# A change to a kernel

A Trainium2 kernel in raw Bass. Each change is traced through the code before it is run; then its result is given, and at the end why.

## The inputs

The reference program's inputs, by name, type and shape:

~~~text
x: float32 [4, 256, 256]
ctx_512: float32 [4, 256, 64]
L0_attn_W_DKV_w: float32 [64, 256]
L0_attn_W_DKV_b: float32 [64]
L0_attn_W_UK_w: float32 [2048, 64]
L0_attn_W_UK_b: float32 [2048]
L0_attn_W_UV_w: float32 [2048, 64]
L0_attn_W_UV_b: float32 [2048]
L0_attn_W_KR_w: float32 [64, 128]
L0_attn_W_KR_b: float32 [64]
L0_attn_W_DQ_w: float32 [192, 256]
L0_attn_W_DQ_b: float32 [192]
L0_attn_W_UQ_w: float32 [2048, 192]
L0_attn_W_UQ_b: float32 [2048]
L0_attn_W_QR_w: float32 [64, 128]
L0_attn_W_QR_b: float32 [64]
L0_attn_W_O_w: float32 [256, 2048]
L0_attn_W_O_b: float32 [256]
L0_xattn_W_k: float32 [64, 64]
L0_xattn_b_k: float32 [64]
L0_xattn_ln_gamma: float32 [256]
L0_xattn_ln_beta: float32 [256]
L0_ffn_w_router: float32 [256]
L0_ffn_wq: float32 [256, 2048]
L0_ffn_bq: float32 [2048]
L0_ffn_wk: float32 [256, 1024]
L0_ffn_bk: float32 [1024]
L0_ffn_wv: float32 [256, 1024]
L0_ffn_bv: float32 [1024]
L0_ffn_wo: float32 [2048, 256]
L0_ffn_w_gate: float32 [256, 1024]
L0_ffn_w_up: float32 [256, 1024]
L0_ffn_w_down: float32 [1024, 256]
L0_ffn_ln1_w: float32 [256]
L0_ffn_ln2_w: float32 [256]
L1_attn_w_qkv: float32 [768, 256]
L1_attn_b_qkv: float32 [768]
L1_attn_w_out: float32 [256, 256]
L1_attn_b_out: float32 [256]
L1_xattn_Wq: float32 [256, 256]
L1_xattn_Wkv_expand: float32 [512, 64]
L1_xattn_Wout: float32 [256, 256]
L1_ffn_gate_weight: float32 [28, 256]
L1_ffn_w_gate: float32 [28, 256, 176]
L1_ffn_w_up: float32 [28, 256, 176]
L1_ffn_w_down: float32 [28, 176, 256]
~~~

## The kernel

This version passes the check below. Parts that the changes do not touch are left out, as marked.

~~~python
import itertools
from collections import namedtuple
from contextlib import ExitStack
import numpy as np
import concourse.bass as bass
from concourse import mybir
F32 = mybir.dt.float32
BF16 = mybir.dt.bfloat16
F32R = mybir.dt.float32r
ALU = mybir.AluOpType
ACT = mybir.ActivationFunctionType
X = mybir.AxisListType.X
# ... lines 13 to 17 left out
RATIO = 1.0
# ... lines 19 to 22 left out
class Chain:
    def __init__(self, sem):
        self.sem, self.n = sem, 0
    def mark(self, ins):
        ins.then_inc(self.sem, 1)
        self.n += 1
class Plan:
    def __init__(self):
        self.seq, self.fills = [], {}
        self.k, self.f = [0] * 8, [0] * 8
    def add(self, name, *args, banks=(), told=True):
        self.seq.append((name, args))
        mine = []
        for b in banks:
            mine.append((b, self.k[b], self.f[b]))
            self.k[b] += 1
            self.f[b] += told
        self.fills[(name, *args)] = mine
def pair_banks(i):
    return ((2, 3), (4, 5))[i % 2] if i < 16 else (6, 7)
def segments(c):
    r0, r1 = c * 128, min(c * 128 + 128, 28 * 176)
    cuts = [r0] + [r for r in range(0, r1, 176) if r > r0] + [r1]
# ... lines 46 to 48 left out
def plan():
    p = Plan()
    add = p.add
# ... lines 52 to 86 left out
    for _ in latents(0, [0, 1, 2, 3, 4, 5]):
# ... lines 88 to 91 left out
    for _ in offsets(0, 3):
# ... lines 93 to 98 left out
    for k in range(-2, NP + 4):
# ... lines 100 to 103 left out
        if 4 <= k:
            if (k - 4) % 8 == 0:
                add("OP0", (k - 4) // 8, banks=[7], told=False)
# ... lines 107 to 132 left out
    for i, n in enumerate([4, 5, 0, 1, 2, 3, 6, 7]):
# ... lines 134 to 136 left out
    for i, h0 in enumerate([16, 20, 0, 4, 8, 12]):
# ... lines 138 to 140 left out
    for g in range(4):
        add("fN", g)
    for g in range(4):
        add("fT", g, banks=[(7, 6, 0, 1)[g]])
    for g in range(4):
        add("fO", g, banks=[bank[g + 1]])
    add("fW", banks=[7])
    add("rms2", banks=[1])
    for hf in range(2):
        add("gu", hf, banks=[2 + 2 * hf, 3 + 2 * hf])
    add("ld_l1")
    add("down", banks=[6])
    add("rest", 1)
    for b in range(4):
        add("put", b, banks=[(0, 2, 3, 4)[b]])
        if b == 0:
            add("l1_stat", 0, 2)
    add("l1_xh", 0, 2)
    add("l1_init")
    add("l1_stat", 2, 8)
# ... lines 161 to 214 stand in the diff
        for g in range(3):
            add("x_kv", b, g, banks=[6])
            yield
    def x_pre(b):
        bk = late_bank(b)
        add("xp_stat", b)
        yield
        add("xp_xh", b)
        yield
        add("xp_tr", b, banks=[bk])
        yield
        add("xp_q", b, 0, banks=[bk])
        yield
        add("xp_q", b, 1, banks=[bk])
        preq.add(b)
        yield
    def x_end(b):
        bk = late_bank(b)
        add("xe_t", b, 0, banks=[bk])
        yield
# ... lines 235 to 255 left out
    def l1x(bs, extra_):
        pairs = [(b, p) for b in bs for p in range(8)]
        asked = []
        def extra():
            if extra_ and next(extra_[0], "end") == "end":
                extra_.pop(0)
        def ask():
            for b in bs:
                if b not in asked and b in x3:
                    asked.append(b)
                    extra_.append(x_pre(b))
        for n in range(len(pairs) + 2):
            if n < len(pairs):
                b, p = pairs[n]
                while b not in preq:
                    ask()
                    extra()
                    yield
            if n >= 2:
                b, p = pairs[n - 2]
                add("xpv", 8 * b + p, banks=pair_banks(8 * b + p)[:1])
                done(b, p, extra_)
                yield
            if 1 <= n <= len(pairs):
                b, p = pairs[n - 1]
                add("xt", 8 * b + p, banks=pair_banks(8 * b + p))
                yield
                if extra_:
                    extra()
                    yield
            if n < len(pairs):
                b, p = pairs[n]
                add("xs", 8 * b + p, banks=pair_banks(8 * b + p))
                if p >= 2:
                    ask()
            yield
            if extra_:
                extra()
                yield
    def l1x_late(bs, extra_):
        for b in bs:
            yield from x_pre(b)
            for p in range(8):
# ... lines 299 to 301 left out
                if extra_ and next(extra_[0], "end") == "end":
                    extra_.pop(0)
# ... lines 304 to 306 left out
                if extra_ and next(extra_[0], "end") == "end":
                    extra_.pop(0)
                yield
                add("xpv", i, banks=pair_banks(i)[:1])
                done(b, p, extra_)
                yield
    def done(b, p, extra_):
        if p == 7:
            if b + 2 < 4:
                extra_.append(x_kv(b + 2))
            extra_.append(x_end(b))
            extra_.append(router(b))
    def moe(hf):
        n0 = hf * NCH
        for c in range(NCH + LAG):
# ... lines 322 to 329 left out
            if c >= LAG:
                n = n0 + c - LAG
                if n == n0:
                    add("y0", hf, banks=[2, 3], told=False)
                add("dn", n)
                if n == n0 + NCH - 1:
                    add("out", hf)
            yield
    def drive(main, side, ratio):
        due = 0.0
        for _ in main:
            due += ratio
            while side is not None and due >= 1.0:
                due -= 1.0
                if next(side, "end") == "end":
                    side = None
        return side
    side = None
    for t in range(8):
        add("l1_tr", t, banks=[2 + t % 4])
        if t == 1:
            side = l1a(0, 8)
            next(side)
    kv = [x_kv(0), x_kv(1)]
    while 0 not in x3:
        next(side)
# ... lines 356 to 362 stand in the diff
        if next(extra_[0], "end") == "end":
            extra_.pop(0)
    add("cw0")
    add("split", 0)
    def second():
        yield from l1x_late((2, 3), extra_)
        while extra_:
            yield from extra_.pop(0)
    side = drive(moe(0), second(), RATIO)
    for _ in side or ():
        pass
    drive(moe(1), None, 0)
    return p
def program(nc, D):
    ctx = ExitStack()
    with ctx:
        P = plan()
        sems = {}
        def sem(name):
            if name not in sems:
                sems[name] = ctx.enter_context(nc.semaphore(name))
            return sems[name]
# ... lines 385 to 388 left out
        full = [sem(f"bank{i}_full") for i in range(8)]
        free = [sem(f"bank{i}_free") for i in range(8)]
        def fills(name, *args):
            return [Fill(B[b], full[b], free[b], k, f) for b, k, f in P.fills[(name, *args)]]
# ... lines 393 to 398 left out
        ident = sb("ident", [128, 128])
# ... lines 400 to 410 left out
        def view(R, off, *shape, parts=128):
# ... lines 412 to 415 left out
            elif len(shape) == 3:
# ... lines 417 to 450 left out
        w1q = fg[:, 0:1536].rearrange("p (a b) -> p a b", a=2)
        b1q = fg[:, 1536:2304]
# ... lines 453 to 465 left out
        Pr = [c2(2, 256) for _ in range(4)]
        Pr += [SelT[:, 4 * i:4 * i + 4, :].rearrange("p a b -> p (a b)").rearrange("p (q k) -> p q k", q=2) for i in range(2)]
        PT = [c2(2, 256) for _ in range(4)]
        bo2 = c2(512, parts=1)
        mx = [c2(2, 2) for _ in range(2)]
        mts = [c2(2, 2) for _ in range(2)]
        nb = [c2(2, 2) for _ in range(2)]
        rsum = [c2(2, 2) for _ in range(2)]
        rc = [c2(2, 2) for _ in range(2)]
# ... lines 475 to 478 left out
        z = [c3(256) for _ in range(2)]
        eX = [c3(256) for _ in range(2)]
# ... lines 481 to 523 left out
        mxf = sb("mxf", [128, 3, 16])
        scf = scz[:, :, :].rearrange("p a b -> p (a b)")
        tmp = Pf.rearrange("p a b -> p (a b)")
        r1_at = r1_base
        def over_r1(name, *shape):
            nonlocal r1_at
            t = nc.alloc_sbuf_tensor_at(name, [128, *shape], F32R, offset=r1_at)
            r1_at += 4 * int(np.prod(shape))
            assert r1_at <= r1_base + 4 * 9248
            return t
        xTh = [over_r1("xTh", 2, 512)]
        xTl = [over_r1("xTl", 2, 512)]
        xTh.append(nc.alloc_sbuf_tensor_at("xTh1", [128, 2, 512], F32R, offset=bqkv_base))
        xTl.append(nc.alloc_sbuf_tensor_at("xTl1", [128, 2, 512], F32R, offset=bqkv_base + 4096))
        hh_ = [over_r1(f"hh{i}", 512) for i in range(3)]
        hl_ = [over_r1(f"hl{i}", 512) for i in range(3)]
        uh_ = [over_r1(f"uh{i}", 512) for i in range(2)]
        ul_ = [over_r1(f"ul{i}", 512) for i in range(2)]
        dh_ = [over_r1(f"dh{i}", 256) for i in range(4)]
        dl_ = [over_r1(f"dl{i}", 256) for i in range(4)]
        c2 = Carve(R2, 13120)
# ... lines 545 to 551 stand in the diff
        ms = [c2(16) for _ in range(2)]
        oaT = [c2(2, 128) for _ in range(2)]
        zin = [c2(2, 256) for _ in range(2)]
        qT_ = [c2(4, 256) for _ in range(2)]
        kT_ = [c2(4, 256) for _ in range(2)]
        va = [c2(2, 16, 17) for _ in range(2)]
        Px = [c2(2, 3, 128) for _ in range(2)]
        PTx = [c2(2, 3, 128) for _ in range(2)]
        OxT = [c2(4, 256), view(fwd_, 1024, 4, 256)]
        Ox = view(fwd_, 0, 2, 256)
        OTx = view(fwd_, 512, 2, 256)
        mxx = [c2(8) for _ in range(2)]
        rcx = c2(2, 16)
        negx = sb("negx3", [128, 3, 128], BF16)
        p30 = [c2(30) for _ in range(2)]
        r30 = [c2(30) for _ in range(2)]
        m8b = [c2(8) for _ in range(2)]
        rr = [c2(4) for _ in range(2)]
        cwr = [c2(28) for _ in range(2)]
        cwT = fg[0:28, 3840:4096]
        cwb = [xh[:, 4 + 2 * i:6 + 2 * i, :].rearrange("p a b -> p (a b)") for i in range(2)]
# ... lines 573 to 576 left out
        ring = [c2(768) for _ in range(NR)]
        thb = [gb[:, :, :].rearrange("p a b -> p (a b)"), sb("thb", [128, 512])[:, :]]
        SH = [128, 4, 16, 16]
        def pv4(buf, i, order):
            v = buf[:, i * 1024:(i + 1) * 1024]
            if order == "hgd":
                return v.rearrange("p (h g d) -> p h g d", g=16, d=16)
            return v.rearrange("p (g h d) -> p g h d", h=16, d=16)
        block = ctx.enter_context(nc.Block())
        @block.sync
        def _(e):
            def load(group, out, name):
                e.dma_start(out, D[name]).then_inc(sem("d_" + group), 16)
            load("i", ident[:, :], "ident")
# ... lines 591 to 624 left out
            def ld_l1():
                u = fills("gu", 1)[1]
                e.wait_ge(u.full, u.f + 1)
                for name, dst in (("w1q", w1q), ("b1q", b1q), ("w1o", w1o), ("b1o", b1o), ("xv", xv), ("xo", xo)):
# ... lines 629 to 631 left out
            def l1_init():
                for n in range(NR):
                    fetch(n)
            def sums(t, half):
                if half == 0:
                    return
                b, c = divmod(t, 2)
                u = fill("sum", t, 0)
# ... lines 640 to 642 left out
                if c == 1:
                    src = D["scr"][b].rearrange("(q h) (m l) d -> (h m) q (l d)", q=2, l=16)
                    if b >= 2:
                        u = fill("ao_t", b - 2)
# ... lines 647 to 654 left out
            def weights(n):
                hf, c = divmod(n, NCH)
                for r0, r1, ex in segments(c):
                    src = D["cwd"][ex:ex + 1, hf * 512:hf * 512 + 512].to_broadcast([r1 - r0, 512])
                    e.dma_start(cwb[n % 2][r0:r1, :], src).then_inc(sem(f"cwb{n % 2}"), 16)
# ... lines 660 to 675 left out
            def out(hf):
                for q in range(2):
                    t0 = 4 * hf + 2 * q
                    u = fills("y0", hf)[q]
                    e.wait_ge(u.free, u.k + 1)
                    e.dma_start(D["outv"][:, t0:t0 + 2, :], x[:, t0:t0 + 2, :]).then_inc(sem("d_out"), 16)
            mine = {"ld_wqkv": ld_wqkv, "ld_bqkv": ld_bqkv, "ld_fgu": ld_fgu, "rest": rest, "ld_l1": ld_l1,
                    "l1_init": l1_init, "sum": sums, "rt_c": rt_c, "cw0": cw0, "up1": up1, "split": split,
# ... lines 684 to 689 left out
        def _(e):
            def mm(out, l, r, start, stop):
                return e.matmul(out, l, r, start=start, stop=stop, skip_group_check=True)
# ... lines 693 to 696 left out
            def tr(out, a, idt=None):
                return e.transpose(out, a, ident[:, :] if idt is None else idt)
            def room(u):
                if u.k:
                    e.wait_ge(u.free, u.k)
# ... lines 702 to 886 left out
            def pick():
                u0, u1, u2 = fills("pick")
                for c in range(2):
                    a = mm(u0.t[0:4, c * 128:c * 128 + 128], scf[:, 5 * c:5 * c + 34:11], ident[:, :], True, True)
                a.then_inc(u0.full, 1)
                e.wait_ge(sem("mask"), 1)
                for c in range(2):
                    a = tr(u1.t[:, c * 4:c * 4 + 4], wk4[:, c * 128:c * 128 + 128], ident[0:4, 0:4])
                a.then_inc(u1.full, 1)
                e.wait_ge(u1.free, u1.k + 1)
# ... lines 897 to 899 left out
            def gather():
                u3, u4, u5, u6, u7 = fills("gather")
# ... lines 902 to 912 left out
                for u, hf in ((u6, 0), (u7, 1)):
# ... lines 914 to 943 left out
            def fS(g):
# ... lines 945 to 949 left out
                for i, h0 in enumerate([16, 20, 0, 4, 8, 12][:g + 3]):
# ... lines 951 to 1004 left out
                        g = fills("gu", m // 4)[1]
                        e.wait_ge(g.free, g.k + 1)
                    a = mm(u.t[:, 0:256], hT[:, m, :], fwd[:, m, :], m == 0, m == 7)
                a.then_inc(u.full, 1)
            def put(b):
                u = fill("put", b)
                room(u)
                for c in range(2):
                    a = mm(u.t[:, c * 256:c * 256 + 256], SelT[:, 2 * b + c, :], xs1, True, True)
                a.then_inc(u.full, 1)
            def l1_tr(t):
                u = fill("l1_tr", t)
                e.wait_ge(sem("xh_l1"), t + 1)
                room(u)
                for c in range(2):
                    a = tr(u.t[:, c * 128:(c + 1) * 128], xh[:, t, c * 128:(c + 1) * 128])
                a.then_inc(u.full, 1)
            def a_mm(t):
                u1, u7 = fills("a_mm", t)
                l = fill("l1_tr", t)
                xs_ = [xT[:, k, t * 128:t * 128 + 128] for k in range(2)]
# ... lines 1026 to 1051 stand in the diff
                e.wait_ge(sem(f"scrr{b}"), 16)
                room(u)
                for q in range(2):
                    for c in range(2):
                        a = tr(u.t[:, (2 * q + c) * 128:(2 * q + c) * 128 + 128], zin[b % 2][:, q, c * 128:c * 128 + 128])
                a.then_inc(u.full, 1)
            def ao_m(b):
                u = fill("ao_m", b)
                room(u)
                for q in range(2):
                    for k in range(2):
                        a = mm(u.t[:, q * 256:q * 256 + 256], oaT[q][:, k, :], w1o[:, k, :], k == 0, k == 1)
                a.then_inc(u.full, 1)
            def x_kv(b, g):
                u = fill("x_kv", b, g)
                if b == 0 and g == 0:
                    e.wait_ge(sem("d_l"), 48)
                room(u)
                for cc in range(2):
                    if g < 2:
                        a = mm(u.t[:, cc * 256:cc * 256 + 256], xk[:, 2 * g + cc, :], ctxT[0:64, b * 256:b * 256 + 256], True, True)
# ... lines 1073 to 1214 left out
            mine = {"lat_tr": lat_tr, "lat_mm": lat_mm, "lat_ckn": lat_ckn, "M": M, "ts": offsets, "U": Uw, "bo": bias_o,
# ... lines 1216 to 1218 left out
                    "rms2": lambda: rms(2), "gu": gu, "down": down, "put": put, "l1_tr": l1_tr, "a_mm": a_mm, "sum": sums,
                    "ao_t": ao_t, "ao_m": ao_m, "x_kv": x_kv, "xp_tr": xp_tr, "xp_q": xp_q, "xs": x_s, "xt": x_t,
# ... lines 1221 to 1226 left out
        def _(e):
# ... lines 1228 to 1230 left out
            def again():
                e.wait_ge(own.sem, own.n)
            def stat(t, src, to, into, var, add):
                own.mark(e.bn_stats(to, src))
                again()
                own.mark(e.bn_aggr(into, to))
                again()
                lns.mark(add(var))
# ... lines 1239 to 1243 left out
            def ln_xh(tiles, name, slots=8):
                for t in tiles:
                    e.wait_ge(sem("rstd"), at_[t])
                    e.tensor_scalar(xh[:, t % slots, :], x[:, t, :], mv[:, t, 0:1], rs[:, t:t + 1], ALU.subtract,
                                    ALU.mult).then_inc(sem(name), 1)
# ... lines 1249 to 1267 left out
            def lat_ckn(hf):
                u = fill("lat_ckn", hf)
                e.wait_ge(u.full, u.f + 1)
                e.tensor_tensor(ckn[:, 4 * hf:4 * hf + 4, 0:64], u.t[:, 0:256].rearrange("p (t c) -> p t c", c=64),
                                bkvb.rearrange("p (o c) -> p o c", o=1).to_broadcast([128, 4, 64]),
# ... lines 1273 to 1284 left out
            def QVe(k):
# ... lines 1286 to 1288 left out
                if j < NP:
# ... lines 1290 to 1292 left out
                    own.mark(e.tensor_copy(q[0][:, :], u.t[:, 0:256]))
                kq = own.n
                if i >= 0:
                    if i >= 2:
                        e.wait_ge(sem("OP"), i - 1)
                    own.mark(e.tensor_copy(o[0][:, :], u.t[:, 256:512]))
# ... lines 1299 to 1301 left out
                if i >= 0:
                    again()
                    a = e.tensor_tensor(o[1][:, :], u.t[:, 256:512], o[0][:, :], ALU.subtract)
                a.then_inc(u.free, 1)
            def S(j):
# ... lines 1307 to 1312 left out
                for hh in range(2):
                    e.wait_ge(us[hh].full, us[hh].f + 1)
                    tv = ts[:, 2 * b:2 * b + 2, 2 * p + hh]
                    own.mark(e.tensor_reduce(mx[s][:, :, hh], us[hh].t[:, :].rearrange("p (q k) -> p q k", q=2), X, ALU.max))
                    again()
                    own.mark(e.scalar_tensor_tensor(out=mts[s][:, :, hh], in0=mx[s][:, :, hh], scalar=SA, in1=tv,
                                                    op0=ALU.mult, op1=ALU.add))
# ... lines 1320 to 1322 left out
                    again()
# ... lines 1324 to 1344 left out
            def x0_bn(b):
                u = fill("x0_sim", b)
                e.wait_ge(u.full, u.f + 1)
                for ic in range(2):
                    t = 2 * b + ic
                    stat(t, u.t[:, ic * 256:ic * 256 + 256], sx[:, t, :], mvx[:, t, :], rx[:, t, 0:1],
                         lambda v, t=t: e.tensor_scalar(v, mvx[:, t, 1:2], 1.0 / 256.0, 1e-6, ALU.mult, ALU.add))
                    at_["x", t] = lns.n
            def x0_z(b):
                u = fill("x0_sim", b)
                for ic in range(2):
                    t = 2 * b + ic
                    e.wait_ge(sem("rstd"), at_["x", t])
                    own.mark(e.tensor_scalar(rx[:, t, 1:2], rx[:, t, 1:2], 1.0 / 16.0, None, ALU.mult))
                    again()
                    a = e.tensor_scalar(z[ic], u.t[:, ic * 256:ic * 256 + 256], mvx[:, t, 0:1], rx[:, t, 1:2],
                                        ALU.subtract, ALU.mult)
                    if ic == 0:
                        own.mark(a)
                    else:
                        a.then_inc(u.free, 1)
            def x0_gb(b):
                u = fill("x0_sim", b)
                for ic in range(2):
                    if ic == 0:
                        again()
                    else:
                        e.wait_ge(u.free, u.k + 1)
                    own.mark(e.tensor_tensor(z[ic], z[ic], gb[:, 0, :], ALU.mult))
                    again()
                    own.mark(e.tensor_tensor(z[ic], z[ic], gb[:, 1, :], ALU.add))
            def x0_exp(b):
                again()
                for ic in range(2):
                    e.tensor_reduce(rx[:, 2 * b + ic, 2:3], z[ic], X, ALU.max, negate=True).then_inc(sem("x0_max"), 1)
            def x0_add(b):
                for ic in range(2):
                    t = 2 * b + ic
                    e.wait_ge(sem("x0_exp"), t + 1)
                    own.mark(e.reciprocal(rx[:, t, 3:4], rx[:, t, 3:4]))
                    again()
                    own.mark(e.scalar_tensor_tensor(out=x[:, t, :], in0=eX[ic], scalar=rx[:, t, 3:4], in1=x[:, t, :],
                                                    op0=ALU.mult, op1=ALU.add))
            def x0_stat2(b):
                again()
# ... lines 1390 to 1392 left out
            def x0_sc(b):
                for ic in range(2):
# ... lines 1395 to 1398 left out
                    elif ic == 0:
                        e.wait_ge(own.sem, at_["sc"])
                    else:
                        again()
                    own.mark(e.tensor_tensor_reduce(junk, xh[:, t, :], wrb, 1.0, 0.0, ALU.mult, ALU.add,
# ... lines 1404 to 1409 left out
            def pick():
                u0, u1, u2 = fills("pick")
# ... lines 1412 to 1415 left out
                for r in range(4):
                    if r:
                        again()
                    own.mark(e.max(m8[:, :], wk4))
                    again()
                    own.mark(e.match_replace(wk4, m8[:, :], wk4, -3.0e38))
                again()
                e.tensor_scalar(wk4, wk4, -3.0e38, None, ALU.is_equal).then_inc(sem("mask"), 1)
                e.wait_ge(u1.full, u1.f + 1)
                e.tensor_copy(mT[:, :, :], u1.t[:, 0:8].rearrange("p (c b) -> p c b", c=2)).then_inc(u1.free, 1)
                e.wait_ge(u1.free, u1.k + 1)
                e.wait_ge(u2.full, u2.f + 1)
                for b in range(4):
                    a = e.scalar_tensor_tensor(out=cT[:, :, b], in0=u2.t[:, b:8:4], scalar=float(32 * b), in1=mT[:, :, b],
                                               op0=ALU.add, op1=ALU.mult)
                    if b < 3:
                        own.mark(a)
# ... lines 1433 to 1441 left out
            def rms(k):
# ... lines 1443 to 1445 left out
                e.tensor_scalar(sm[:, col:col + 1], sm[:, col:col + 1], 1.0 / 256.0, 1e-6, ALU.mult,
                                ALU.add).then_inc(sem("ms"), 1)
                e.wait_ge(sem("rms_g"), k)
                e.tensor_scalar(xn, src, sm[:, col:col + 1], None, ALU.mult).then_inc(sem("xn"), 1)
                e.wait_ge(u.full, u.f + 1)
                for c in range(2):
                    a = e.tensor_scalar(nT[:, c, :], u.t[:, c * 128:c * 128 + 128], cols[:, ln_col + c:ln_col + c + 1],
                                        None, ALU.mult)
                a.then_inc(u.free, 1)
            def rms1():
# ... lines 1456 to 1460 left out
                own.mark(e.tensor_scalar(sm[:, 2:3], sm[:, 1:2], 0.5, 0.5, ALU.mult, ALU.add))
# ... lines 1462 to 1468 left out
            def rot(i, h0):
# ... lines 1470 to 1475 left out
                cb = cs[:, 0:64].rearrange("p (o d) -> p o d", o=1).to_broadcast([128, 4, 64])
                sb_ = cs[:, 64:128].rearrange("p (o d) -> p o d", o=1).to_broadcast([128, 4, 64])
# ... lines 1478 to 1486 left out
                e.tensor_tensor(r1_, q1_, cb, ALU.mult)
                own.mark(e.tensor_tensor(ta, q2_, sb_, ALU.mult))
                k1 = own.n
                e.tensor_tensor(r2_, q2_, cb, ALU.mult)
                own.mark(e.tensor_tensor(tb, q1_, sb_, ALU.mult))
                e.wait_ge(own.sem, k1)
                e.tensor_tensor(r1_, r1_, ta, ALU.subtract)
                again()
                e.tensor_tensor(r2_, r2_, tb, ALU.add).then_inc(sem("rot_v"), 1)
            def fS(g):
# ... lines 1497 to 1499 left out
                own.mark(e.tensor_reduce(mxf[:, 0, 4 * g:4 * g + 4], sv, X, ALU.max))
                again()
                e.tensor_scalar(mxf[:, 1, 4 * g:4 * g + 4], mxf[:, 0, 4 * g:4 * g + 4], -SF, None,
                                ALU.mult).then_inc(sem("fmax"), 1)
            def fN(g):
                u = fill("fS", g)
                e.wait_ge(u.free, u.k + 1)
                own.mark(e.reciprocal(mxf[:, 2, 4 * g:4 * g + 4], mxf[:, 2, 4 * g:4 * g + 4]))
                again()
                rb = mxf[:, 2, 4 * g:4 * g + 4].rearrange("p (g o) -> p g o", o=1).to_broadcast([128, 4, 128])
                e.tensor_tensor(Pf[:, 4 * g:4 * g + 4, :], Pf[:, 4 * g:4 * g + 4, :], rb, ALU.mult).then_inc(sem("Pf"), 1)
# ... lines 1511 to 1519 left out
            def gu(hf):
# ... lines 1521 to 1523 left out
                e.scalar_tensor_tensor(out=th, in0=th, scalar=1.0, in1=g.t[:, :], op0=ALU.add, op1=ALU.mult).then_inc(g.free, 1)
                e.wait_ge(v.full, v.f + 1)
                e.wait_ge(g.free, g.k + 1)
                e.scalar_tensor_tensor(out=hT[:, 4 * hf:4 * hf + 4, :].rearrange("p a b -> p (a b)"), in0=th, scalar=0.5,
                                       in1=v.t[:, :], op0=ALU.mult, op1=ALU.mult).then_inc(v.free, 1)
            def down():
                u, w = fill("down"), fill("fW")
                e.wait_ge(w.free, w.k + 1)
                own.mark(e.tensor_tensor(xs1, xs1, xs, ALU.subtract))
                e.wait_ge(u.full, u.f + 1)
                again()
                e.tensor_tensor(xs1, u.t[:, 0:256], xs1, ALU.add).then_inc(u.free, 1)
                e.wait_ge(u.free, u.k + 1)
                own.mark(e.tensor_scalar(xs1, xs1, sm[:, 2:3], None, ALU.mult))
            def put(b):
                u = fill("put", b)
                xv_ = x[:, 2 * b:2 * b + 2, :]
                e.wait_ge(u.full, u.f + 1)
                e.tensor_tensor(xv_, u.t[:, :].rearrange("p (q n) -> p q n", q=2), xv_, ALU.add).then_inc(u.free, 1)
            def l1_stat(t0, t1):
                u = fill("put", 0 if t0 == 0 else 3)
                e.wait_ge(u.free, u.k + 1)
                ln_stat(range(t0, t1))
            def l1_xh(t0, t1):
                ln_xh(range(t0, t1), "xh_l1")
            def l1_init():
                e.wait_ge(sem("d_m"), 96)
            def a_add(t):
# ... lines 1552 to 1577 stand in the diff
                s = t % 2
                Sv = Sx[s].rearrange("p (h g) -> p h g", g=16)
                e.wait_ge(sem("r1"), 4 * t + 4)
                own.mark(e.tensor_reduce(ms[s], Sv, X, ALU.max))
                again()
                e.tensor_tensor(Sv, Sv, ms[s].rearrange("p (h o) -> p h o", o=1).to_broadcast([128, 16, 16]),
                                ALU.subtract).then_inc(sem("a_s"), 1)
            def sm2(t):
                s = t % 2
                Sv = Sx[s].rearrange("p (h g) -> p h g", g=16)
                e.wait_ge(sem("a_e"), t + 1)
                own.mark(e.tensor_reduce(ms[s], Sv, X, ALU.add))
                again()
                own.mark(e.reciprocal(ms[s], ms[s]))
# ... lines 1592 to 1604 stand in the diff
                e.wait_ge(u.full, u.f + 1)
                e.tensor_tensor(xv_, u.t[:, :].rearrange("p (q n) -> p q n", q=2), xv_, ALU.add).then_inc(u.free, 1)
                e.wait_ge(u.free, u.k + 1)
                own.mark(e.tensor_tensor(xv_, xv_, b1o.rearrange("p (o n) -> p o n", o=1).to_broadcast([128, 2, 256]),
                                         ALU.add))
                at_["x3", b] = own.n
            def xp_stat(b):
                e.wait_ge(own.sem, at_["x3", b])
                ln_stat((2 * b, 2 * b + 1))
            def xp_xh(b):
                ln_xh((2 * b, 2 * b + 1), "xh_x", 4)
            def x_s(i):
                us = fills("xs", i)
                m, b0 = mxx[i % 2], pair_banks(i)[0]
                for u in us:
                    e.wait_ge(u.full, u.f + 1)
                if i >= 2:
                    for w in fills("xs", i - 2):
                        e.wait_ge(w.free, w.k + 1)
                e.tensor_reduce(m[:, 0:2], PS[:, b0:b0 + 2, 0:128], X, ALU.max)
                own.mark(e.tensor_reduce(m[:, 2:4], PS[:, b0:b0 + 2, 128:384], X, ALU.max))
                again()
                e.tensor_scalar(m[:, 4:8], m[:, 0:4], -SX, None, ALU.mult).then_inc(sem("x_nm"), 1)
# ... lines 1628 to 1639 left out
            def xe_t(b, qc):
# ... lines 1641 to 1643 left out
                own.mark(e.reciprocal(rcx[:, qc, :], src[:, :, 16]))
# ... lines 1645 to 1647 left out
                again()
                e.tensor_tensor(Ox[:, qc, :].rearrange("p (h d) -> p h d", d=16), src[:, :, 0:16],
                                rcx[:, qc, :].rearrange("p (h o) -> p h o", o=1).to_broadcast([128, 16, 16]),
                                ALU.mult).then_inc(u.free, 1)
# ... lines 1652 to 1667 left out
            def rt_k(b):
                u = fill("rt_g", b)
                got = [None, None]
                def step(s, ins):
                    own.mark(ins)
# ... lines 1673 to 1679 left out
                for s in range(2):
                    after(s)
                    step(s, e.tensor_scalar(p30[s][:, 0:28], p30[s][:, 0:28], rr[s][:, 2:3], None, ALU.mult))
# ... lines 1683 to 1700 left out
                for s in range(2):
# ... lines 1702 to 1705 left out
                    e.tensor_scalar(cwr[s], r30[s][:, 0:28], rr[s][:, 3:4], None, ALU.mult).then_inc(sem("cwr"), 1)
# ... lines 1707 to 1712 left out
            def up0(n):
                if n < NCH:
                    u, th = fill("up0", n), thb[n % 2]
                    e.wait_ge(sem("th"), n + 1)
                    e.scalar_tensor_tensor(out=th, in0=th, scalar=1.0, in1=u.t[:, :], op0=ALU.add,
                                           op1=ALU.mult).then_inc(u.free, 1)
            def up1(n):
                u = fill("up1", n)
                th, g = thb[n % 2], fill("up0", n)
                e.wait_ge(u.full, u.f + 1)
                e.wait_ge(g.free, g.k + 1)
                if n < NCH:
                    a = e.scalar_tensor_tensor(out=th, in0=th, scalar=0.5, in1=u.t[:, :], op0=ALU.mult, op1=ALU.mult)
                else:
                    a = e.tensor_tensor(th, u.t[:, :], th, ALU.mult)
                a.then_inc(u.free, 1)
                e.wait_ge(sem(f"cwb{n % 2}"), 16 * cw_n[n])
                e.wait_ge(u.free, u.k + 1)
                e.tensor_tensor(th, cwb[n % 2], th, ALU.mult).then_inc(sem("hw"), 1)
            def out(hf):
                us = fills("y0", hf)
                e.wait_ge(sem("dn"), NCH * (hf + 1))
                for q in range(2):
                    t0 = 4 * hf + 2 * q
                    xv_ = x[:, t0:t0 + 2, :]
                    e.tensor_tensor(xv_, us[q].t[:, :].rearrange("p (q n) -> p q n", q=2), xv_, ALU.add).then_inc(us[q].free, 1)
            mine = {"lat_stat": lat_stat, "lat_xh": lat_xh, "lat_mm": lat_mm, "lat_ckn": lat_ckn, "M": M, "U": Uw, "QVe": QVe,
                    "S": S, "norm": norm, "OP": OP, "x0_stat": x0_stat, "x0_xh": x0_xh, "x0_bn": x0_bn,
                    "x0_z": x0_z, "x0_gb": x0_gb, "x0_exp": x0_exp, "x0_add": x0_add, "x0_stat2": x0_stat2,
# ... lines 1742 to 1748 stand in the diff
                if name in mine:
                    mine[name](*args)
        @block.scalar
        def _(e):
            own = Chain(sem("act"))
            def copy(out, a):
                return e.activation(out, a, ACT.Copy)
            e.wait_ge(sem("const"), 1)
            e.activation(early[:, :], mh[:, :], ACT.Exp)
            e.dma_start(wdkv, D["wdkv"]).then_inc(sem("d_c"), 16)
            e.dma_start(wdq, D["wdq"]).then_inc(sem("d_c"), 16)
            e.dma_start(cols[:, :], D["cols"]).then_inc(sem("d_c"), 16)
            e.dma_start(bkvb, D["bkvb"]).then_inc(sem("d_c"), 16)
            e.dma_start(buv, D["buv"]).then_inc(sem("d_s2"), 16)
            e.dma_start(bo, D["bo"]).then_inc(sem("d_s2"), 16)
            def lat_tr(t):
                u = fill("lat_tr", t)
                e.wait_ge(u.full, u.f + 1)
                copy(xT[:, :, t * 128:(t + 1) * 128], u.t[:, 0:256].rearrange("p (c n) -> p c n", c=2)).then_inc(u.free, 1)
            def lat_mm(hf, i):
# ... lines 1769 to 1901 left out
            def sm1(t):
                e.wait_ge(sem("a_s"), t + 1)
                e.activation(Sx[t % 2], Sx[t % 2], ACT.Exp, scale=1.0 / 16.0).then_inc(sem("a_e"), 1)
            def sums(t, half):
                if half == 1:
                    u = fill("sum", t, 0)
                    e.wait_ge(sem("sums"), 4 * t + 4)
# ... lines 1909 to 1911 left out
            def ao_t(b):
                u = fill("ao_t", b)
                e.wait_ge(u.full, u.f + 1)
                if b:
                    w = fill("ao_m", b - 1)
# ... lines 1917 to 1995 left out
            def split(n):
# ... lines 1997 to 2000 left out
                else:
                    w = fill("sum", 3, 0)
# ... lines 2003 to 2025 left out
            mine = {"lat_tr": lat_tr, "lat_mm": lat_mm, "M": M, "ts": offsets, "U": Uw, "bo": bias_o, "kvT": kvT_,
                    "kvn": kvn_, "S": S, "T": T, "x0_tr": x0_tr, "x0_kv": x0_kv, "x0_exp": x0_exp, "rest": rest,
                    "gather": gather, "rms1": rms1, "selT": selT, "qkT": qkT_, "fS": fS, "fT": fT, "fO": fO,
                    "rms2": lambda: rms(2), "gu": gu, "l1_tr": l1_tr, "sm1": sm1, "sum": sums, "ao_t": ao_t, "x_kv": x_kv,
# ... lines 2030 to 2035 left out
        def _(e):
            own = Chain(sem("pool"))
            n_ln = 0
            def again():
                e.wait_ge(own.sem, own.n)
# ... lines 2041 to 2053 left out
            def ln(tiles):
                for t in tiles:
                    rstd((rs[:, t:t + 1], rs[:, t:t + 1]))
            def norm(j):
                e.wait_ge(sem("rc"), j + 1)
                for hh in range(2):
                    for qc in range(2):
                        p = Pr[2 * (j % 3) + hh][:, qc, :]
                        e.tensor_scalar(p, p, rc[j % 2][:, qc, hh:hh + 1], None, ALU.mult).then_inc(sem("norm"), 1)
# ... lines 2063 to 2077 left out
            def rot(i, h0):
# ... lines 2079 to 2084 left out
                cb = cs[:, 0:64].rearrange("p (o d) -> p o d", o=1).to_broadcast([128, 4, 64])
                sb_ = cs[:, 64:128].rearrange("p (o d) -> p o d", o=1).to_broadcast([128, 4, 64])
# ... lines 2087 to 2089 left out
                e.wait_ge(u.free, u.k + 1)
                if i == 1:
                    u4 = fills("gather")[1]
                    e.wait_ge(u4.free, u4.k + 1)
                own.mark(e.tensor_tensor(r1_, q1_, cb, ALU.mult))
                own.mark(e.tensor_tensor(ta, q2_, sb_, ALU.mult))
                own.mark(e.tensor_tensor(r2_, q2_, cb, ALU.mult))
                own.mark(e.tensor_tensor(tb, q1_, sb_, ALU.mult))
                again()
                own.mark(e.tensor_tensor(r1_, r1_, ta, ALU.subtract))
                e.tensor_tensor(r2_, r2_, tb, ALU.add).then_inc(sem("rot_g"), 1)
            def l1_init():
                for s in range(2):
                    e.memset(va[s][:, :, :, 16:17], 1.0).then_inc(sem("l1_set"), 1)
                for i in range(2):
                    e.memset(OxT[i], 0.0).then_inc(sem("l1_set"), 1)
                e.memset(negx[:, 1, :], 0.0).then_inc(sem("l1_set"), 1)
                e.wait_ge(sem("d_kb"), 32)
                e.tensor_copy(negx[:, 0, :], negm[:, 0, :]).then_inc(sem("l1_set"), 1)
                e.tensor_copy(negx[:, 2, :], negm[:, 0, :]).then_inc(sem("l1_set"), 1)
# ... lines 2110 to 2132 stand in the diff
                e.wait_ge(sem("rt_x"), 2 * b + 2)
                e.tensor_tensor(xTl[hf][:, :, hs], xT[:, :, b * 256:b * 256 + 256], xTh[hf][:, :, hs],
                                ALU.subtract).then_inc(sem("xTl"), 1)
            def split(n):
                s, r, d = n % 2, ring[n % NR], n % 4
                e.wait_ge(sem("uh"), n + 1)
                e.tensor_tensor(ul_[s][:, :], r[:, 0:512], uh_[s][:, :], ALU.subtract).then_inc(sem("ul"), 1)
                e.wait_ge(sem("dh"), n + 1)
                e.tensor_tensor(dl_[d][:, :], r[:, 512:768], dh_[d][:, :], ALU.subtract).then_inc(sem("dl"), 1)
            def up1(n):
                m = n % 3
                e.wait_ge(sem("hh"), n + 1)
                e.tensor_tensor(hl_[m][:, :], thb[n % 2], hh_[m][:, :], ALU.subtract).then_inc(sem("hl"), 1)
            def pair(b):
                ln((2 * b, 2 * b + 1))
# ... lines 2148 to 2154 stand in the diff
                    mine[name](*args)
def lay(inp):
    f = np.float32
    i = {k: np.asarray(v) for k, v in inp.items()}
    d = {}
    def kc(w):
        return w.reshape(-1, 128, w.shape[1]).transpose(1, 0, 2)
    def bcast(v):
        return np.broadcast_to(v.reshape(1, -1), (128, v.size))
    d["x"] = i["x"].reshape(8, 128, 256).transpose(1, 0, 2)
    d["ident"] = np.eye(128, dtype=f)
    wk = i["L0_attn_W_DKV_w"].T
    d["wdkv"] = kc(np.concatenate([wk, wk], 1))
    d["wdq"] = kc(i["L0_attn_W_DQ_w"].T)
    cols = np.zeros((128, 8), f)
    cols[:, 0] = np.concatenate([i["L0_attn_W_DKV_b"]] * 2)
    cols[:, 1] = i["L0_attn_W_DQ_b"][0:128]
    cols[0:64, 2] = i["L0_attn_W_DQ_b"][128:192]
    cols[:, 3:5] = i["L0_ffn_ln1_w"].reshape(2, 128).T
    cols[:, 5:7] = i["L0_ffn_ln2_w"].reshape(2, 128).T
# ... lines 2175 to 2201 left out
    d["w1q"] = kc(i["L1_attn_w_qkv"].T)
    d["b1q"] = bcast(i["L1_attn_b_qkv"])
# ... lines 2204 to 2215 left out
    for u, nm in enumerate(("L1_ffn_w_gate", "L1_ffn_w_up")):
        a = i[nm].transpose(0, 2, 1).reshape(4928, 2, 128)
        full = np.zeros((NCH * 128, 2, 128), f)
        full[0:4928] = a
        full = full.reshape(NCH, 128, 2, 128).transpose(0, 3, 2, 1)
# ... lines 2221 to 2229 left out
def kernel(**inputs):
    import concourse.bacc as _bacc
    from concourse.bass_utils import run_bass_kernel_spmd as _run
# ... lines 2233 to 2242 left out
~~~

## The check

Each version is built for the chip and then run in the instruction-level simulator with its race detector on. The run must end, and the outputs must be finite and agree with the reference within bounds. A version can fail by a data race, a semaphore race, a deadlock, NaN or inf, wrong values, a read of memory that it has not written, or a refusal by the build. The simulator fills memory that was never written with NaN and refuses most reads of bytes that still belong to an earlier tile.

## Change 1, to the kernel above

~~~diff
--- before.py
+++ after.py
@@ -161,54 +161,49 @@
     add("l1_xh", 2, 8)
     x3, preq, cwc = set(), set(), set()
     def l1a_out(b):
-        add("ao_t", b, banks=[1])
+        add("ao_t", b, banks=[0])
         yield
-        add("ao_m", b, banks=[1])
+        add("ao_m", b, banks=[0])
         x3.add(b)
         yield
     def l1a(t0, t1):
+        def products(t):
+            add("a_add", t)
+            yield
+            for i in range(4):
+                add("m1", t, i)
+                yield
+            if t + 1 < t1:
+                add("a_mm", t + 1, banks=[1, 7])
         add("a_mm", t0, banks=[1, 7])
-        add("a_add", t0)
-        yield
-        add("m1", t0, (0, 1))
-        add("m1", t0, (2, 3))
-        yield
+        yield from products(t0)
         for t in range(t0, t1):
-            nx = t + 1 < t1
-            add("r1", t, 1)
-            if nx:
-                add("a_mm", t + 1, banks=[1, 7])
+            for i in range(4):
+                add("r1", t, i)
+                yield
+            add("sm1", t)
             yield
-            add("r1", t, 3)
             if t > t0:
-                add("m2", t - 1, 3, 2)
-            yield
-            add("r1", t, 0)
-            if t > t0:
+                add("sum", t - 1, 0, banks=[0], told=False)
+            if t + 1 < t1:
+                for n, _ in enumerate(products(t + 1)):
+                    if n == 2 and t > t0:
+                        add("sum", t - 1, 1)
+                    yield
+            elif t > t0:
                 add("sum", t - 1, 1)
-            yield
-            add("r1", t, 2)
-            yield
-            add("sm1", t)
-            if nx:
-                add("a_add", t + 1)
-            yield
-            if nx:
-                add("m1", t + 1, (0, 1))
-                yield
-                add("m1", t + 1, (2, 3))
-                yield
             add("sm2", t)
-            yield
-            add("m2", t, 1, 0)
-            add("sum", t, 0, banks=[0], told=False)
+            add("m2", t)
             yield
             if t % 2 == 0 and t > t0:
                 yield from l1a_out(t // 2 - 1)
-        add("m2", t1 - 1, 3, 2)
-        yield
+        for _ in range(3):
+            yield
+        add("sum", t1 - 1, 0, banks=[0], told=False)
+        for _ in range(3):
+            yield
         add("sum", t1 - 1, 1)
-        for _ in range(5):
+        for _ in range(4):
             yield
         yield from l1a_out(t1 // 2 - 1)
     def x_kv(b):
@@ -356,7 +351,7 @@
         if kv and next(kv[0], "end") == "end":
             kv.pop(0)
     extra_ = []
-    side = drive(l1x((0, 1), extra_), side, 0.85)
+    side = drive(l1x((0, 1), extra_), side, 0.75)
     for _ in side or ():
         pass
     while 1 not in cwc:
@@ -545,7 +540,7 @@
         pr = fwo_
         pr2 = r3.R[:, 0:2048]
         bq = Carve(bqkv, 4096, 2496)
-        q1 = [bq(768) for _ in range(2)]
+        q1 = [bq(512) for _ in range(2)]
         sT = Carve(SelT[:, :, :].rearrange("p a b -> p (a b)"), 1024)
         Sx = [sT(256) for _ in range(2)]
         oa = [sT(256) for _ in range(2)]
@@ -1026,26 +1021,23 @@
                 if t == 0:
                     e.wait_ge(sem("d_m"), 96)
                 e.wait_ge(l.free, l.k + 1)
+                room(u7)
+                for k in range(2):
+                    a = mm(u7.t[:, :], xs_[k], w1q[:, k, 256:768], k == 0, k == 1)
+                a.then_inc(u7.full, 1)
                 room(u1)
                 for k in range(2):
-                    a = mm(u1.t[:, :], xs_[k], w1q[:, k, 0:512], k == 0, k == 1)
+                    a = mm(u1.t[:, 0:256], xs_[k], w1q[:, k, 0:256], k == 0, k == 1)
                 a.then_inc(u1.full, 1)
-                room(u7)
-                for k in range(2):
-                    a = mm(u7.t[:, 0:256], xs_[k], w1q[:, k, 512:768], k == 0, k == 1)
-                a.then_inc(u7.full, 1)
             def sums(t, half):
                 u = fill("sum", t, 0)
                 if half == 0:
                     room(u)
-                for i in ((1, 0), (3, 2))[half]:
-                    if i % 2:
-                        e.wait_ge(sem("m2v"), 2 * t + 1 + i // 2)
-                    else:
-                        e.wait_ge(sem("m2g"), 2 * t + 1 + i // 2)
+                for i in ((0, 1), (2, 3))[half]:
+                    e.wait_ge(sem("m2"), 4 * t + i + 1)
                     for g in range(4):
                         o = i % 2 * 1024 + g * 256
-                        a = mm(u.t[:, 0:256], ident[:, :], pr2[:, o:o + 256], i == 1 and g == 0, i == 2 and g == 3)
+                        a = mm(u.t[:, 0:256], ident[:, :], pr2[:, o:o + 256], i == 0 and g == 0, i == 3 and g == 3)
                     a.then_inc(sem("sums"), 1)
             def ao_t(b):
                 u = fill("ao_t", b)
@@ -1552,26 +1544,30 @@
                 u1, u7 = fills("a_mm", t)
                 s = t % 2
                 if t >= 2:
-                    e.wait_ge(sem("m2g"), 2 * t - 2)
-                    e.wait_ge(sem("m2v"), 2 * t - 2)
+                    e.wait_ge(sem("m2"), 4 * t - 4)
+                e.wait_ge(u7.full, u7.f + 1)
+                e.tensor_tensor(q1[s], u7.t[:, :], b1q[:, 256:768], ALU.add).then_inc(u7.free, 1)
                 e.wait_ge(u1.full, u1.f + 1)
-                e.tensor_tensor(q1[s][:, 0:512], u1.t[:, :], b1q[:, 0:512], ALU.add).then_inc(u1.free, 1)
-                e.wait_ge(u7.full, u7.f + 1)
-                e.tensor_tensor(q1[s][:, 512:768], u7.t[:, 0:256], b1q[:, 512:768], ALU.add).then_inc(u7.free, 1)
-            def m1(t, ii):
-                i = ii[1]
-                q3 = q1[t % 2][:, 0:256].rearrange("p (h o d) -> p h o d", o=1, d=16)
-                k3 = q1[t % 2][:, 256:512].rearrange("p (o g d) -> p o g d", o=1, d=16).to_broadcast(SH)
-                if i == 1:
-                    u = fills("a_mm", t)[1]
-                    e.wait_ge(u.free, u.k + 1)
-                own.mark(e.tensor_tensor(pv4(pr, i, "hgd"), q3[:, 4 * i:4 * i + 4].to_broadcast(SH), k3, ALU.mult))
+                own.mark(e.tensor_tensor(u1.t[:, 0:256], u1.t[:, 0:256], b1q[:, 0:256], ALU.add))
+            def m1(t, i):
+                u1, u7 = fills("a_mm", t)
+                q3 = u1.t[:, 0:256].rearrange("p (h o d) -> p h o d", o=1, d=16)
+                k3 = q1[t % 2][:, 0:256].rearrange("p (o g d) -> p o g d", o=1, d=16).to_broadcast(SH)
+                if i == 0:
+                    e.wait_ge(u7.free, u7.k + 1)
+                    again()
+                a = e.tensor_tensor(pv4(pr, i, "hgd"), q3[:, 4 * i:4 * i + 4].to_broadcast(SH), k3, ALU.mult)
+                if i == 3:
+                    a.then_inc(u1.free, 1)
+                else:
+                    own.mark(a)
                 at_["m1", t, i] = own.n
             def r1(t, i):
-                if i % 2:
+                if i < 3:
                     e.wait_ge(own.sem, at_["m1", t, i])
                 else:
-                    e.wait_ge(sem("m1g"), 2 * t + 1 + i // 2)
+                    u1 = fills("a_mm", t)[0]
+                    e.wait_ge(u1.free, u1.k + 1)
                 Sv = Sx[t % 2][:, i * 64:i * 64 + 64].rearrange("p (h g) -> p h g", g=16)
                 e.tensor_reduce(Sv, pv4(pr, i, "hgd"), X, ALU.add).then_inc(sem("r1"), 1)
             def sm1(t):
@@ -1592,13 +1588,6 @@
                 again()
                 e.tensor_tensor(Sv, Sv, ms[s].rearrange("p (h o) -> p h o", o=1).to_broadcast([128, 16, 16]),
                                 ALU.mult).then_inc(sem("a_p"), 1)
-            def m2(t, i, j):
-                Pg = Sx[t % 2].rearrange("p (h g o) -> p g h o", g=16, o=1)[:, 4 * i:4 * i + 4].to_broadcast(SH)
-                vg = q1[t % 2][:, 512 + 64 * i:576 + 64 * i].rearrange("p (g o d) -> p g o d", o=1, d=16).to_broadcast(SH)
-                e.wait_ge(sem("a_p"), t + 1)
-                if t or i == 3:
-                    e.wait_ge(sem("sums"), 4 * t - 1 if i == 1 else 4 * t + 1)
-                e.tensor_tensor(pv4(pr2, 1, "ghd"), Pg, vg, ALU.mult).then_inc(sem("m2v"), 1)
             def ao_m(b):
                 u = fill("ao_m", b)
                 xv_ = x[:, 2 * b:2 * b + 2, :]
@@ -1742,7 +1731,7 @@
                     "x0_xh2": x0_xh2, "x0_sc": x0_sc, "rest": rest, "pick": pick, "gather": gather, "rms1": rms1,
                     "qkv": qkv_, "rot": rot, "fS": fS, "fN": fN, "fO": fO, "fW": fW, "rms2": lambda: rms(2), "gu": gu,
                     "down": down, "put": put, "l1_stat": l1_stat, "l1_xh": l1_xh, "l1_init": l1_init, "a_add": a_add,
-                    "m1": m1, "r1": r1, "sm1": sm1, "sm2": sm2, "m2": m2, "ao_m": ao_m, "xp_stat": xp_stat, "xp_xh": xp_xh,
+                    "m1": m1, "r1": r1, "sm1": sm1, "sm2": sm2, "ao_m": ao_m, "xp_stat": xp_stat, "xp_xh": xp_xh,
                     "xs": x_s, "xpv": x_pv, "xe_t": xe_t, "xe_m": xe_m, "rt_stat": rt_stat, "rt_xh": rt_xh, "rt_g": rt_g,
                     "rt_k": rt_k, "rt_c": rt_c, "up0": up0, "up1": up1, "out": out}
             for name, args in P.seq:
@@ -2110,23 +2099,15 @@
                 for i in range(2):
                     e.memset(p30[i][:, 28:29], 2.0).then_inc(sem("l1_set"), 1)
                     e.memset(p30[i][:, 29:30], 3.0).then_inc(sem("l1_set"), 1)
-            def m1(t, ii):
-                i = ii[0]
-                q3 = q1[t % 2][:, 0:256].rearrange("p (h o d) -> p h o d", o=1, d=16)
-                k3 = q1[t % 2][:, 256:512].rearrange("p (o g d) -> p o g d", o=1, d=16).to_broadcast(SH)
-                if i == 0:
-                    u = fills("a_mm", t)[1]
-                    e.wait_ge(u.free, u.k + 1)
-                if t:
-                    e.wait_ge(sem("r1"), 4 * t - 1 + i // 2)
-                e.tensor_tensor(pv4(pr, i, "hgd"), q3[:, 4 * i:4 * i + 4].to_broadcast(SH), k3, ALU.mult).then_inc(sem("m1g"), 1)
-            def m2(t, i, j):
-                Pg = Sx[t % 2].rearrange("p (h g o) -> p g h o", g=16, o=1)[:, 4 * j:4 * j + 4].to_broadcast(SH)
-                vg = q1[t % 2][:, 512 + 64 * j:576 + 64 * j].rearrange("p (g o d) -> p g o d", o=1, d=16).to_broadcast(SH)
+            def m2(t):
                 e.wait_ge(sem("a_p"), t + 1)
-                if t or j == 2:
-                    e.wait_ge(sem("sums"), 4 * t if j == 0 else 4 * t + 2)
-                e.tensor_tensor(pv4(pr2, 0, "ghd"), Pg, vg, ALU.mult).then_inc(sem("m2g"), 1)
+                for i in range(4):
+                    Pg = Sx[t % 2].rearrange("p (h g o) -> p g h o", g=16, o=1)[:, 4 * i:4 * i + 4].to_broadcast(SH)
+                    v = q1[t % 2][:, 256 + 64 * i:320 + 64 * i]
+                    vg = v.rearrange("p (g o d) -> p g o d", o=1, d=16).to_broadcast(SH)
+                    if 4 * t + i >= 2:
+                        e.wait_ge(sem("sums"), 4 * t + i - 1)
+                    e.tensor_tensor(pv4(pr2, i % 2, "ghd"), Pg, vg, ALU.mult).then_inc(sem("m2"), 1)
             def rt_tr(b):
                 hf, c0 = divmod(b, 2)
                 hs = slice(c0 * 256, c0 * 256 + 256)
@@ -2148,7 +2129,7 @@
             mine = {"lat_stat": lambda hf: ln(range(4 * hf, 4 * hf + 4)), "lat_mm": lat_mm, "norm": norm, "x0_stat": pair,
                     "x0_bn": x0_bn,
                     "x0_stat2": pair, "rest": rest, "rms1": lambda: rms(1), "rot": rot, "rms2": lambda: rms(2),
-                    "l1_stat": lambda t0, t1: ln(range(t0, t1)), "l1_init": l1_init, "m1": m1, "m2": m2, "xp_stat": pair,
+                    "l1_stat": lambda t0, t1: ln(range(t0, t1)), "l1_init": l1_init, "m2": m2, "xp_stat": pair,
                     "rt_stat": pair, "rt_tr": rt_tr, "split": split, "up1": up1}
             for name, args in P.seq:
                 if name in mine:
~~~

### Trace

1. The hunks, in order.
   - `l1a_out`: `ao_t`, `ao_m` move from bank 1 to bank 0.
   - `l1a`: reordered; `sum(t-1, 0)` now comes after `sm1(t)`, and `m2(t)` is one entry.
   - `drive(l1x((0, 1), ...))`: ratio 0.85 to 0.75.
   - `q1`: 768 to 512 columns (k and v only).
   - PE `a_mm`: bank 7 gets k and v (512 columns), bank 1 gets q (256). PE `sums`: waits on one semaphore `m2`.
   - DVE `a_add`, `m1`, `r1`: q biased in place in PSUM; all `m1` on DVE; DVE `m2` removed.
   - Pool: `m1` removed; `m2(t)` does four products in one plan entry.
   - Both `mine` tables follow.

2. Operands of `a_add` and `m1`. `u1.t[:, 0:256] = u1.t[:, 0:256] + b1q[:, 0:256]` has one PSUM input and an fp32 PSUM output on VectorE, and `m1` reads q from PSUM and k from SBUF. The Trainium skill's PSUM page allows VectorE one PSUM tensor input per instruction, so both are legal. Pool's `m2` reads only `Sx` and `q1` and writes `pr2`; `q1` is carved from `bqkv`, so Pool touches no PSUM.

3. Is q ready and not overwritten? `own.mark(...)` in `a_add` is followed in `m1` i=0 by `again()` and `u7.free >= u7.k + 1`. The bank 1 release is `a.then_inc(u1.free, 1)` at i=3, after three earlier readers. `a_mm(t+1)` does `room(u1)`, and VectorE is strict FIFO. `r1` for i<3 waits on `own`, for i=3 on `u1.free`. Each fill of bank 1 and of bank 7 is freed once. Closed.

4. Does `pr` get rewritten while `r1` reads it? `products(t+1)` stands after `sm1(t)`, and both `r1(t, i)` and `m1(t+1, i)` run on DVE in queue order. DVE's `sm1` also waits `r1 >= 4t+4` before any `m1(t+1)` is issued. Closed by that wait.

5. Is `q1[s]` overwritten while Pool uses it? For t=2, `a_add` waits `m2 >= 4`, which is all of tile 0; for t=7 it waits 24, all of tile 5. The slices fit: k at 0:256, v at `256 + 64*i` up to 512.

6. Bank 0. `sum(t-1, 0)` and `sum(t-1, 1)` are one fill. `ao_t` is planned after `sum(t-1, 1)` in the even iterations, and `ao_m` after it; each uses `room`. No shared-bank overlap shows inside `l1a`. The banks of `late_bank` are in left-out lines.

7. Counts in `m2` against `sums`. Product n = 4t+i writes `pr2` half i%2, last read by the matmuls of product n-2, whose increment makes `sums` n-1. The wait is `sums >= 4t+i-1`. For t=0: none, none, 1, 2. For t=2: 7, 8, 9, 10. For t=7: 27, 28, 29, 30. The PE wait `m2 >= 4t+i+1` matches. The numbers protect the two halves. Pool, however, cannot leave `m2(2)` until PE has executed `sum(2, 0)`, since `sums` stands at 8 after tiles 0 and 1.

8. Question: what lies in the plan between `m2(t)` and `sum(t, 0)`? Each engine walks `for name, args in P.seq`, so its queue follows the plan. Before the change `add("m2", t, 1, 0)` was directly followed by `add("sum", t, 0, ...)`, and the second pair of products came later. Now `m2(t)`, a yield, possibly `l1a_out`, then four yields of `r1(t+1, i)` and one after `sm1(t+1)` come first.

9. Early trips by hand. After `m2(0)`: `r1(1, 0..3)`, `sm1(1)`, `sum(0, 0)`. Nothing PE meets from `l1a` there needs Pool past `m2(0)`, so PE arrives and raises `sums` to 1 and 2; Pool finishes. After `m2(1)`: `r1(2, .)`, `sm1(2)`, `sum(1, 0)`, `products(3)` with `sum(1, 1)`. The same holds, with `sums` 8 at the end.

10. Trip t=2. The plan gets `sm2(2)`, `m2(2)`, yield, `ao_t(0)`, yield, `ao_m(0)`, `x3.add(0)`, yield. `while 0 not in x3: next(side)` then ends, with `sum(2, 0)` not yet planned. `drive(l1x((0, 1), extra_), side, 0.75)` starts.
   - Main step 1: `0 not in preq`; `ask()` appends `x_pre(0)`; `extra()` adds `xp_stat(0)`. due = 0.75, no side step.
   - Main step 2: `xp_xh(0)`. due = 1.5, side adds `r1(3, 0)`, due 0.5.
   - Main step 3: `xp_tr(0)`. due = 1.25, side adds `r1(3, 1)`.
   `sum(2, 0)` needs `r1(3, 2)`, `r1(3, 3)` and `sm1(3)` planned first. So `xp_stat(0)`, `xp_xh(0)` and `xp_tr(0)` stand between `m2(2)` and `sum(2, 0)`.

11. Who waits on whom? Pool's table has `"xp_stat": pair`, and `pair` calls `ln`, which calls `rstd((rs[:, t:t + 1], ...))`. It sits in Pool's queue behind `m2(2)`. The Trainium skill's PSUM page calls the GpSimd queue strict FIFO, and a sequencer stopped at a semaphore wait does not reach the later entry. DVE's `xp_xh(0)` does `e.wait_ge(sem("rstd"), at_[t])`, supplied by that `rstd`. Its result is counted on `xh_x`, and PE's `xp_tr(0)` transposes that `xh`. The bodies of `rstd` and `xp_tr` are left out, but `xp_tr` needs this normalized data.

12. The cycle with values. Pool: `m2(2)` i=2 at `sums >= 9`, with `sums` = 8. PE: at `xp_tr(0)`, before `sum(2, 0)`, which would give 9. DVE: at `xp_xh(0)`, waiting for `rstd`. Pool's `rstd` for tiles 0 and 1 stands behind `m2(2)`. Could an earlier increment release it? No: `sums` rises only in PE's `sums`, and the 8 earlier ones are spent. Could `rstd` have been reached from earlier entries? No: `xp_stat(0)` needs `x3` from `ao_m(0)`, and `at_` is set afresh by `ln_stat` in `xp_stat`. The cycle closes on every schedule, because the order is fixed by the plan.

13. Remaining places. The sync engine's `sum` handling keys on the same `fill("sum", t, 0)`; its left-out lines cannot be checked. The removed DVE `m2` took its `a_p` and `sums` waits along, and Pool's version keeps both. Stale `m1g`, `m2g`, `m2v` names no longer appear in printed lines.

14. Weighing. Operands, slices and slot counts hold; no race or bad value precedes the stall. The forecast is a hang at tile 2 of the layer-1 attention: Pool in `m2(2)`, DVE in `xp_xh(0)`, PE in `xp_tr(0)`. The only reserve is the unseen bodies of `rstd` and `xp_tr`.

Verdict before the run: it deadlocks (chance of passing: 8 in 100).

### Result

The version deadlocked.

~~~text
DeadlockException: Deadlock detected!
simulate(): machine quiescent with 34 timeline(s) still parked — deadlock:
  core 0 I-11576: parked on SemWait { wait: SyncWait { sync_type: semaphore, id: 172, ant_name: Some("sums"), wait_mode: sem_ge_imm, wait_value: Some(9), wait_reg: None }, receive_overhead_ns: 35 }
  core 0 I-142: parked on SemWait { wait: SyncWait { sync_type: semaphore, id: 108, ant_name: Some("bank0_free"), wait_mode: sem_ge_imm, wait_value: Some(35), wait_reg: None }, receive_overhead_ns: 0 }
  core 0 I-2752: parked on SemWait { wait: SyncWait { sync_type: semaphore, id: 173, ant_name: Some("xh_x"), wait_mode: sem_ge_imm, wait_value: Some(1), wait_reg: None }, receive_overhead_ns: 29 }
[cut]
~~~

## Trying a fix

Steps 10 to 12 hold: `sums` at 9 is Pool's third product in `m2(2)`, and `xh_x` at 1 is PE in `xp_tr(0)`. `bank0_free` at 35 is likely the sync engine awaiting `sum(2, 0)`; the message is cut. Products 2 and 3 must follow `sum(t, 0)` in the plan.

~~~diff
--- before.py
+++ after.py
@@ -186,4 +186,5 @@
             if t > t0:
                 add("sum", t - 1, 0, banks=[0], told=False)
+                add("m2", t - 1, 1)
             if t + 1 < t1:
                 for n, _ in enumerate(products(t + 1)):
@@ -194,5 +195,5 @@
                 add("sum", t - 1, 1)
             add("sm2", t)
-            add("m2", t)
+            add("m2", t, 0)
             yield
             if t % 2 == 0 and t > t0:
@@ -201,4 +202,5 @@
             yield
         add("sum", t1 - 1, 0, banks=[0], told=False)
+        add("m2", t1 - 1, 1)
         for _ in range(3):
             yield
@@ -2100,7 +2102,7 @@
                     e.memset(p30[i][:, 28:29], 2.0).then_inc(sem("l1_set"), 1)
                     e.memset(p30[i][:, 29:30], 3.0).then_inc(sem("l1_set"), 1)
-            def m2(t):
+            def m2(t, half):
                 e.wait_ge(sem("a_p"), t + 1)
-                for i in range(4):
+                for i in (2 * half, 2 * half + 1):
                     Pg = Sx[t % 2].rearrange("p (h g o) -> p g h o", g=16, o=1)[:, 4 * i:4 * i + 4].to_broadcast(SH)
                     v = q1[t % 2][:, 256 + 64 * i:320 + 64 * i]
~~~

`m2(t, 0)` now waits at most for `sums` at 4t, raised by `sum(t - 1, 1)`, already planned; `m2(t, 1)` stands directly after the `sum(t, 0)` it needs. `a_add(t + 1)` waits for `m2` at 4t, supplied by the preceding `m2(t - 1, 1)`, which also guards `Sx`. Counts are unchanged. The risk is a second fault: banks 1 and 7 are now held longer, and `late_bank` and the router's banks are left out. Chance of passing: 77 in 100.

The patched version passed the check.

The pass confirms that splitting `m2` cures the circular wait; it was not run on a chip. "Products 2 and 3 must follow `sum(t, 0)`" is too strong: `m2(0)` and `m2(1)` passed with them before it, since no entry between needed Pool. The split gives up the single `m2(t)` entry, while all four products stay on Pool. The bank risk did not show. The reading of `bank0_free` is a guess at left-out lines, which the pass does not test.

## Why change 1 failed

The deciding rule comes from the code: every engine walks `P.seq` in one order, so an entry that waits for something a later entry supplies hangs when the supplier, or an entry that it must follow or depends on, needs work that stands behind the waiting entry in the waiting engine's queue. Here `xp_tr(0)` stands before the supplier `sum(2, 0)` in PE's queue. The original kernel was protected by the same split, `add("m2", t, 1, 0)` and `add("m2", t - 1, 3, 2)`.

A chip would likely hang too: the Trainium skill's PSUM page makes the GpSimd queue strict FIFO, and its page on debugging hangs lists unsatisfiable waits.

The trace in hindsight. The verdict before the run was right. Step 12 decided it, from the thresholds of step 7 and the plan order of step 10. The counts recheck: `sums` 7, 8, 9, 10 for t=2 and 27 to 30 for t=7; `due` 0.75, 1.5, 1.25. Steps 11 and 12 rested on the unprinted bodies of `rstd`, `xp_tr` and `ln_stat`. The parked `xh_x` wait supports the PE link; the printed part of the message does not show DVE at `rstd`. The patch changes only where Pool's products 2 and 3 stand, and the wait on `xh_x` then ends, which bears out that it depended on work behind them. Step 13 left the sync engine's `sum` lines open, and the message does not name the entry behind I-142. Step 6 left `late_bank` open; the passing run of the patched version raised no fault there.

To carry over. When several products are merged into one plan entry with semaphore waits inside, check for each threshold whether the entries raising it are planned earlier; where one is planned later, check that neither the raising entry nor anything it must follow or depends on needs work placed behind the wait in the waiting engine's queue, counting entries that other generators insert at the yields.
